# A change to a kernel

A Trainium2 kernel in Tile for eight cores. Each change is traced through the code before it is run; then its result is given, and at the end why.

## The inputs

From the reference program:

~~~python
kernel_name = 'mk_conv_seq_d1_conv_nhwc128_465bcd'
~~~

The reference program's inputs, by name, type and shape, before any split over the cores:

~~~text
x: bfloat16 [16, 64, 128, 128]
L0_conv_wq: bfloat16 [128, 128]
L0_conv_bq: bfloat16 [128]
L0_conv_wk: bfloat16 [128, 128]
L0_conv_bk: bfloat16 [128]
L0_conv_wv: bfloat16 [128, 128]
L0_conv_bv: bfloat16 [128]
L0_conv_wo: bfloat16 [128, 128]
L0_conv_bo: bfloat16 [128]
L0_conv_w1: bfloat16 [128, 512]
L0_conv_b1: bfloat16 [512]
L0_conv_w2: bfloat16 [512, 128]
L0_conv_b2: bfloat16 [128]
L0_conv_ln1_g: bfloat16 [128]
L0_conv_ln1_b: bfloat16 [128]
L0_conv_ln2_g: bfloat16 [128]
L0_conv_ln2_b: bfloat16 [128]
~~~

## The kernel

This version passes the check below.

~~~python
from contextlib import ExitStack
import concourse.bass as bass
import concourse.tile as tile
from concourse import mybir
from concourse.libnrt import PhysicalAddress, get_dma_mask_from_physical, logical_to_physical_core_id
from concourse.masks import make_identity
F32 = mybir.dt.float32
BF = mybir.dt.bfloat16
ACTF = mybir.ActivationFunctionType
ALU = mybir.AluOpType
AX = mybir.AxisListType
EPS = 1e-5
NSEQ = 128
GS = 4
NG = NSEQ // GS
NSB = 11
CHUNKS = [2] * 10 + [1] + [1] * NSB
NCH = len(CHUNKS)
CSTART = [sum(CHUNKS[:i]) for i in range(NCH)]
CHUNK_OF = [c for c in range(NCH) for _ in range(CHUNKS[c])]
def input_shard_spec():
    return {}
def exact_pass(env):
    tc, nc = env["tc"], env["nc"]
    x, out_rows, mm, psS = env["x"], env["out_rows"], env["mm"], env["psS"]
    wq, wk, wv, bqf, ident = env["wq"], env["wk"], env["wv"], env["bqf"], env["ident"]
    woC, Cm, boC, meanc, W1a, G, w2C = (env[k] for k in ("woC", "Cm", "boC", "meanc", "W1a", "G", "w2C"))
    g2b, l2b = env["g2b"], env["l2b"]
    with tc.tile_pool(name="exact", bufs=1) as fb:
        epsc = fb.tile([128, 1], F32, name="epsc")
        nc.vector.memset(epsc[:], EPS)
        m96 = fb.tile([128, 128], BF, name="m96")
        nc.vector.memset(m96[:], 0.0)
        nc.vector.memset(m96[:, 96:97], 1.0 / 128)
        with tc.For_i(0, 8 * NSEQ * 128, 128) as i:
            xs = fb.tile([128, 128], BF, name="xs")
            nc.sync.dma_start(out=xs[:], in_=x[bass.ds(i, 128), :])
            pt = mm(BF)
            nc.tensor.transpose(pt[:, 0:128], xs[:], ident[:])
            xc = fb.tile([128, 128], BF, name="xc")
            nc.vector.tensor_copy(xc[:], pt[:, 0:128])
            qk = fb.tile([128, 4, 128], BF, name="qk")
            pq = mm(F32, (128, 4, 128))
            nc.tensor.matmul(pq[:, 0, :], wq[:], xc[:], start=True, stop=True)
            nc.tensor.matmul(pq[:, 1, :], wk[:], xc[:], start=True, stop=True)
            nc.vector.tensor_scalar(out=qk[:, 0, :], in0=pq[:, 0, :], scalar1=bqf[:, 0:1], scalar2=None, op0=ALU.add)
            nc.vector.tensor_copy(qk[:, 1, :], pq[:, 1, :])
            pq2 = mm(F32, (128, 4, 128))
            nc.tensor.matmul(pq2[0:112, 0, :], wq[:, 16:128], xc[:], start=True, stop=True)
            nc.tensor.matmul(pq2[0:112, 1, :], wk[:, 16:128], xc[:], start=True, stop=True)
            nc.vector.tensor_scalar(out=qk[0:112, 2, :], in0=pq2[0:112, 0, :], scalar1=bqf[0:112, 1:2], scalar2=None, op0=ALU.add)
            nc.vector.tensor_copy(qk[0:112, 3, :], pq2[0:112, 1, :])
            pv = mm()
            nc.tensor.matmul(pv[:, 0:128], xc[:], wv[:], start=True, stop=True)
            v = fb.tile([128, 128], BF, name="v")
            nc.vector.tensor_copy(v[:], pv[:, 0:128])
            S = [psS.tile([128, 2, 512], F32, name=n) for n in ("SA", "SB")]
            for eo in range(2):
                for j in range(4):
                    r = slice(32 * j, 32 * j + 16)
                    nc.tensor.matmul(S[j // 2][:, j % 2, eo * 128:(eo + 1) * 128], qk[r, 2 * eo, :], qk[r, 2 * eo + 1, :],
                                     start=True, stop=True, tile_position=(32 * j, 0))
            P = fb.tile([128, 8, 128], BF, name="P")
            mx = fb.tile([128, 8], F32, name="mx")
            nb = fb.tile([128, 8], F32, name="nb")
            for j in range(4):
                nc.vector.tensor_reduce(out=mx[:, 2 * j:2 * j + 2], in_=S[j // 2][:, j % 2, 0:256].rearrange("p (e n) -> p e n", e=2), axis=AX.X, op=ALU.max)
            nc.vector.tensor_scalar(out=nb[:], in0=mx[:], scalar1=-0.25, scalar2=None, op0=ALU.mult)
            for h in range(8):
                j, eo = h // 2, h % 2
                nc.scalar.activation(P[:, h, :], S[j // 2][:, j % 2, eo * 128:(eo + 1) * 128], ACTF.Exp, scale=0.25, bias=nb[:, h:h + 1])
            D = fb.tile([128, 8, 1], F32, name="D")
            nc.vector.tensor_reduce(out=D[:, :, 0], in_=P[:], axis=AX.X, op=ALU.add)
            rc = fb.tile([128, 8, 1], F32, name="rc")
            nc.vector.reciprocal(rc[:], D[:])
            PT = fb.tile([128, 8, 128], BF, name="PT")
            for q in range(2):
                pp = mm(BF)
                for h in range(4):
                    nc.tensor.transpose(pp[:, h * 128:(h + 1) * 128], P[:, q * 4 + h, :], ident[:])
                nc.vector.tensor_copy(PT[:, q * 4:q * 4 + 4, :].rearrange("p h n -> p (h n)"), pp[:])
            po = mm()
            for h in range(8):
                nc.tensor.matmul(po[:, h * 16:(h + 1) * 16], PT[:, h, :], v[:, h * 16:(h + 1) * 16], start=True, stop=True)
            On = fb.tile([128, 8, 16], BF, name="On")
            nc.vector.tensor_tensor(out=On[:], in0=po[:, 0:128].rearrange("p (h d) -> p h d", h=8), in1=rc[:].to_broadcast([128, 8, 16]), op=ALU.mult)
            pot = mm(BF)
            nc.tensor.transpose(pot[:, 0:128], On[:].rearrange("p h d -> p (h d)"), ident[:])
            OT = fb.tile([128, 128], BF, name="OT")
            nc.vector.tensor_copy(OT[:], pot[:, 0:128])
            py = mm()
            nc.tensor.matmul(py[:, 0:128], woC[:, 0, :], OT[:], start=True, stop=False)
            nc.tensor.matmul(py[:, 0:128], Cm[:], xc[:], start=False, stop=True)
            yc = fb.tile([128, 128], BF, name="yc")
            nc.vector.tensor_scalar(out=yc[:], in0=py[:, 0:128], scalar1=boC[:], scalar2=None, op0=ALU.add)
            sq = fb.tile([128, 128], BF, name="sq")
            nc.vector.tensor_tensor(out=sq[:], in0=yc[:], in1=yc[:], op=ALU.mult)
            pr = mm()
            nc.tensor.matmul(pr[:, 0:128], m96[:], sq[:], start=True, stop=True)
            nc.tensor.matmul(pr[:, 128:129], sq[:], meanc[:], start=True, stop=True)
            ln = fb.tile([128, 128], F32, name="ln")
            nc.scalar.activation(ln[96:97, :], pr[96:97, 0:128], ACTF.Ln, bias=epsc[96:97, :])
            nc.scalar.activation(yc[96:97, :], ln[96:97, :], ACTF.Exp, scale=0.5)
            e2 = fb.tile([128, 1], F32, name="e2")
            nc.vector.tensor_scalar(out=e2[:], in0=pr[:, 128:129], scalar1=EPS, scalar2=EPS * EPS, op0=ALU.mult, op1=ALU.add)
            pf = mm(F32, (128, 4, 128))
            for f in range(4):
                nc.tensor.matmul(pf[:, f, :], W1a[:, f * 128:(f + 1) * 128], yc[:], start=True, stop=True)
            hT = fb.tile([128, 4, 128], BF, name="hT")
            nc.scalar.activation(hT[:], pf[:], ACTF.Relu)
            pz = mm()
            nc.tensor.matmul(pz[:, 0:128], yc[:], G[:], start=True, stop=False)
            for f in range(4):
                nc.tensor.matmul(pz[:, 0:128], hT[:, f, :], w2C[:, f, :], start=False, stop=(f == 3))
            st = fb.tile([128, 6], F32, name="st")
            mv = fb.tile([128, 2], F32, name="mv")
            nc.vector.bn_stats(st[:], pz[:, 0:128])
            nc.vector.bn_aggr(mv[:], st[:])
            v2 = fb.tile([128, 1], F32, name="v2")
            nc.vector.tensor_tensor(out=v2[:], in0=mv[:, 1:2], in1=e2[:], op=ALU.add)
            lv = fb.tile([128, 1], F32, name="lv")
            nc.scalar.activation(lv[:], v2[:], ACTF.Ln)
            r2 = fb.tile([128, 1], F32, name="r2")
            nc.scalar.activation(r2[:], lv[:], ACTF.Exp, scale=-0.5)
            z1 = fb.tile([128, 128], BF, name="z1")
            nc.vector.scalar_tensor_tensor(out=z1[:], in0=pz[:, 0:128], scalar=r2[:], in1=g2b[:, 0, :], op0=ALU.mult, op1=ALU.mult)
            z2 = fb.tile([128, 128], BF, name="z2")
            nc.vector.tensor_tensor(out=z2[:], in0=z1[:], in1=l2b[:, 0, :], op=ALU.add)
            nc.sync.dma_start(out=out_rows[bass.ds(i, 128), :], in_=z2[:])
def kernel(tc, ins, outs):
    nc = tc.nc
    w = {k.replace("L0_conv_", ""): v for k, v in ins.items()}
    x = w["x"][:, :, :, :].flatten().rearrange("(n m) -> n m", m=128)
    out_rows = outs[0][:, :, :, :].flatten().rearrange("(n m) -> n m", m=128)
    out = outs[0][:, :, :, :].flatten().rearrange("(r n m) -> r n m", r=8, m=128)
    land = [nc.dram_tensor(f"land{c}", [7, CHUNKS[c] * GS * 128, 128], BF) for c in range(NCH - NSB)]
    dd = [nc.dram_tensor(f"dd{g}", [512], BF) for g in range(NG)]
    with (
        tc.tile_pool(name="const", bufs=1) as const,
        tc.tile_pool(name="work", bufs=2) as work,
        tc.tile_pool(name="deep", bufs=6) as deep,
    ):
        nc.scalar.preload_act_table_set("natural_log_exp_and_others")
        xT = const.tile([128, NSEQ * 128], BF, name="xT")
        def xload(a, b):
            for arm in tc.SwitchCoreId([mybir.EngineType.SP], n=128):
                o = (arm.logical % 8) * NSEQ * 128
                nc.sync.dma_start_transpose(out=xT[:, a:b], in_=x[o + a:o + b, :])
        xload(0, 512)
        xload(512, 2048)
        def load(name, src, shape):
            t = const.tile(shape, BF, name=name)
            nc.scalar.dma_start(out=t[:], in_=src)
            return t
        wq = load("wq_s", w["wq"][:, :], [128, 128])
        wk = load("wk_s", w["wk"][:, :], [128, 128])
        bqc = const.tile([128, 2], BF, name="bqc")
        nc.vector.memset(bqc[:], 0.0)
        nc.gpsimd.dma_start(out=bqc[:, 0:1], in_=w["bq"][:].rearrange("(p o) -> p o", o=1))
        nc.gpsimd.dma_start(out=bqc[0:112, 1:2], in_=w["bq"][16:128].rearrange("(p o) -> p o", o=1))
        wv = load("wv_s", w["wv"][:, :], [128, 128])
        bqf = const.tile([128, 2], F32, name="bqf")
        nc.vector.tensor_copy(bqf[:], bqc[:])
        NV = 3
        Vx = [const.tile([128, GS, 8, 17], BF, name=f"Vx{i}") for i in range(NV)]
        for v in Vx:
            nc.gpsimd.memset(v[:, :, :, 16:17], 1.0)
        nhalf = const.tile([128, 4], F32, name="nhalf")
        nc.gpsimd.memset(nhalf[:], -0.5)
        phalf = const.tile([128, 4], F32, name="phalf")
        nc.gpsimd.memset(phalf[:], 0.5)
        vecs = const.tile([128, 128], BF, name="vecs")
        nc.vector.memset(vecs[:], 0.0)
        ident = const.tile([128, 128], BF, name="ident")
        make_identity(nc, ident[:])
        for i, n in enumerate(["bv", "bo", "ln1_g", "ln1_b", "b2"]):
            nc.gpsimd.dma_start(out=vecs[i:i + 1, :], in_=w[n][:].rearrange("(o m) -> o m", o=1))
        g2b = const.tile([128, 1, 128], BF, name="g2b")
        nc.gpsimd.dma_start(out=g2b[:, 0, :], in_=w["ln2_g"][:].rearrange("(o m) -> o m", o=1).to_broadcast([128, 128]))
        l2b = const.tile([128, 1, 128], BF, name="l2b")
        nc.gpsimd.dma_start(out=l2b[:, 0, :], in_=w["ln2_b"][:].rearrange("(o m) -> o m", o=1).to_broadcast([128, 128]))
        Cm = const.tile([128, 128], BF, name="Cm")
        nc.vector.tensor_scalar(out=Cm[:], in0=ident[:], scalar1=-1.0 / 128, scalar2=None, op0=ALU.add)
        meanc = const.tile([128, 1], BF, name="meanc")
        nc.vector.memset(meanc[:], 1.0 / 128)
        e96 = const.tile([1, 128], BF, name="e96")
        nc.vector.memset(e96[:], 0.0)
        nc.vector.memset(e96[:, 96:97], 1.0)
        onesr = const.tile([128, 128], BF, name="onesr")
        nc.vector.memset(onesr[:], 1.0)
        Z96 = const.tile([128, 128], BF, name="Z96")
        nc.vector.memset(Z96[:], 0.0)
        woC = const.tile([128, 1, 128], BF, name="woC")
        w2C = const.tile([128, 4, 128], BF, name="w2C")
        W1a = const.tile([128, 512], BF, name="W1a")
        G = const.tile([128, 128], BF, name="G")
        boC = const.tile([128, 1], F32, name="boC")
        cols = const.tile([128, 128], BF, name="cols")
        colf = const.tile([128, 8], F32, name="colf")
        AT = const.tile([128, 128], BF, name="AT")
        negg = const.tile([128, 1], F32, name="negg")
        def center(t, src, n):
            s = const.tile([128, n], F32, name=f"csum{n}")
            nc.vector.tensor_reduce(out=s[:], in_=src, axis=AX.X, op=ALU.add)
            nc.vector.tensor_scalar(out=s[:], in0=s[:], scalar1=1.0 / 128, scalar2=None, op0=ALU.mult)
            nc.vector.tensor_tensor(out=t[:], in0=src, in1=s[:].rearrange("p (n o) -> p n o", o=1).to_broadcast([128, n, 128]), op=ALU.subtract)
        landS = [const.tile([128, 7, 2, 2, 128], BF, name=f"landS{i}") for i in range(NSB)]
        flags = const.tile([128, 8, 2], F32, name="flags")
        nc.gpsimd.memset(flags[:], 1.0)
        mine = const.tile([128, 2], F32, name="mine")
        shared = [flags[:]] + [t[:] for t in land] + [t[:] for t in landS]
        rcps = const.tile([128, NG * 2, 16], F32, name="rcps")
        with (
            tc.tile_pool(name="psS", bufs=1, space=bass.MemoryType.PSUM) as psS,
            tc.tile_pool(name="psM", bufs=1, space=bass.MemoryType.PSUM) as psM,
        ):
            bank = {"O1": 0, "Q": 1, "K": 2, "Zb": 3}
            turn = [0]
            def mm(dt=F32, shape=(128, 512), slot=None):
                if slot is None:
                    k = turn[0] % 4
                    turn[0] += 1
                else:
                    k = bank[slot]
                return psM.tile(list(shape), dt, name=f"mm{k}", tag=f"mm{k}")
            def plan_banks():
                B = bank
                B["F0"] = B["V"] = B["Za"] = B["O1"]
                B["Y"] = B["T"] = B["Q"]
                B["F1"] = B["F2"] = B["K"]
                B["O0"] = B["F3"] = B["Zb"]
            def next_banks():
                B = bank
                B["O1"], B["Q"], B["K"] = B["Q"], B["K"], B["O1"]
                plan_banks()
            plan_banks()
            T = {}
            def qk(g):
                xg = xT[:, g * 512:(g + 1) * 512]
                QK = work.tile([128, 2, 512], BF, name="QK", bufs=4)
                Qp = mm(slot="Q")
                nc.tensor.matmul(Qp[:], wq[:], xg, start=True, stop=True)
                Kp = mm(slot="K")
                nc.tensor.matmul(Kp[:], wk[:], xg, start=True, stop=True)
                nc.vector.tensor_scalar(out=QK[:, 0, :], in0=Qp[:], scalar1=bqf[:, 0:1], scalar2=None, op0=ALU.add)
                nc.vector.tensor_copy(QK[:, 1, :], Kp[:])
                QKs = work.tile([128, 2, 512], BF, name="QKs", bufs=4)
                nc.sync.dma_start(out=QKs[0:112, :, :], in_=QK[16:128, :, :])
                T["QK", g] = (QK, QKs)
            def qk_first():
                xg = xT[:, 0:512]
                QK = work.tile([128, 2, 512], BF, name="QK", bufs=4)
                QKs = work.tile([128, 2, 512], BF, name="QKs", bufs=4)
                ps = [mm() for _ in range(4)]
                nc.tensor.matmul(ps[0][:], wq[:], xg, start=True, stop=True)
                nc.tensor.matmul(ps[1][:], wk[:], xg, start=True, stop=True)
                nc.tensor.matmul(ps[2][0:112, :], wq[:, 16:128], xg, start=True, stop=True)
                nc.tensor.matmul(ps[3][0:112, :], wk[:, 16:128], xg, start=True, stop=True)
                nc.vector.tensor_scalar(out=QK[:, 0, :], in0=ps[0][:], scalar1=bqf[:, 0:1], scalar2=None, op0=ALU.add)
                nc.scalar.copy(QK[:, 1, :], ps[1][:])
                nc.vector.tensor_scalar(out=QKs[0:112, 0, :], in0=ps[2][0:112, :], scalar1=bqf[0:112, 1:2], scalar2=None, op0=ALU.add)
                nc.scalar.copy(QKs[0:112, 1, :], ps[3][0:112, :])
                T["QK", 0] = (QK, QKs)
            def prep1a():
                pt = mm(BF)
                nc.tensor.transpose(pt[:, 0:128], vecs[:], ident[:])
                nc.vector.tensor_copy(cols[:], pt[:, 0:128])
                nc.vector.tensor_copy(colf[:], pt[:, 0:8])
                center(woC, wo[:].rearrange("p (n m) -> p n m", n=1), 1)
            def prep1b():
                p3 = mm()
                nc.tensor.matmul(p3[:, 0:1], woC[:, 0, :], cols[:, 0:1], start=True, stop=False)
                nc.tensor.matmul(p3[:, 0:1], Cm[:], cols[:, 1:2], start=False, stop=True)
                nc.vector.tensor_copy(boC[:], p3[:, 0:1])
            def prep2a():
                nc.vector.tensor_scalar(out=AT[:], in0=ident[:], scalar1=colf[:, 2:3], scalar2=None, op0=ALU.mult)
                nc.vector.tensor_scalar(out=negg[:], in0=colf[:, 2:3], scalar1=-1.0, scalar2=None, op0=ALU.mult)
                nc.vector.tensor_scalar(out=AT[96:97, :], in0=onesr[96:97, :], scalar1=negg[96:97, 0:1], scalar2=None, op0=ALU.mult)
                nc.vector.tensor_copy(AT[:, 96:97], cols[:, 3:4])
                nc.vector.tensor_copy(Z96[:, 96:97], cols[:, 4:5])
            def prep2b():
                p1 = mm()
                nc.tensor.matmul(p1[:], AT[:], w1[:], start=True, stop=False)
                nc.tensor.matmul(p1[:], e96[:], b1row[:], start=False, stop=True)
                nc.vector.tensor_copy(W1a[:], p1[:])
                p2 = mm()
                nc.tensor.matmul(p2[:, 0:128], AT[:], Cm[:], start=True, stop=False)
                nc.tensor.matmul(p2[:, 0:128], Z96[:], Cm[:], start=False, stop=True)
                nc.vector.tensor_copy(G[:], p2[:, 0:128])
            def vproj(g):
                Vp = mm(slot="V")
                for s in range(GS):
                    nc.tensor.matmul(Vp[:, s * 128:(s + 1) * 128], xT[:, g * 512 + s * 128:g * 512 + (s + 1) * 128], wv[:], start=True, stop=True)
                V = Vx[g % NV]
                nc.vector.tensor_copy(V[:, :, :, 0:16], Vp[:].rearrange("p (s h d) -> p s h d", s=GS, h=8))
            def scores(g, u):
                QK, QKs = T["QK", g]
                S = [psS.tile([128, 2, 512], F32, name=n) for n in ("SA", "SB")]
                groups = ((0, 1, 2, 3),) if g >= 5 else ((0, 1), (2, 3))
                for js in groups:
                    for eo in range(2):
                        for sq in range(2):
                            src = QK if eo == 0 else QKs
                            tc0 = (u * 2 + sq) * 128
                            for j in js:
                                r = slice(32 * j, 32 * j + 16)
                                nc.tensor.matmul(S[j // 2][:, j % 2, (sq * 2 + eo) * 128:(sq * 2 + eo + 1) * 128],
                                                 src[r, 1, tc0:tc0 + 128], src[r, 0, tc0:tc0 + 128],
                                                 start=True, stop=True, tile_position=(32 * j, 0))
                P = work.tile([128, 4, 512], BF, name="P")
                T["S", g, u] = S
                T["P", g, u] = P
            def expo(g, u, hf):
                nc.scalar.activation(T["P", g, u][:, 2 * hf:2 * hf + 2, :], T["S", g, u][hf][:], ACTF.Exp, scale=0.25)
            def av(g, u):
                P = T.pop(("P", g, u))
                V = Vx[g % NV]
                Ot = mm(slot=f"O{u}")
                O = Ot[:, 0:272].rearrange("p (s h d) -> p s h d", s=2, h=8)
                for sq in range(2):
                    for h in range(8):
                        j, eo = h // 2, h % 2
                        nc.tensor.matmul(O[:, sq, h, :], P[:, j, (sq * 2 + eo) * 128:(sq * 2 + eo + 1) * 128],
                                         V[:, u * 2 + sq, h, :], start=True, stop=True)
                T["O", g, u] = Ot
                return Ot
            def rcp(g, u):
                O = T["O", g, u][:, 0:272].rearrange("p (s h d) -> p s h d", s=2, h=8)
                rc = rcps[:, g * 2 + u, :].rearrange("p (s h o) -> p s h o", s=2, o=1)
                nc.vector.reciprocal(rc, O[:, :, :, 16:17])
            def norm(g, u):
                O = T.pop(("O", g, u))[:, 0:272].rearrange("p (s h d) -> p s h d", s=2, h=8)
                rc = rcps[:, g * 2 + u, :].rearrange("p (s h o) -> p s h o", s=2, o=1)
                if u == 0:
                    T["On", g] = work.tile([128, 4, 8, 16], BF, name="On")
                nc.vector.tensor_tensor(out=T["On", g][:, 2 * u:2 * u + 2], in0=O[:, :, :, 0:16], in1=rc.to_broadcast([128, 2, 8, 16]), op=ALU.mult)
            def transp(g):
                OTp = mm(BF, slot="T")
                On = T.pop(("On", g))
                for s in range(4):
                    nc.tensor.transpose(OTp[:, s * 128:(s + 1) * 128], On[:, s, :, :].rearrange("p h d -> p (h d)"), ident[:])
                OTs = work.tile([128, 512], BF, name="OTs")
                nc.vector.tensor_copy(OTs[:], OTp[:])
                T["OT", g] = OTs
            def ystage(g):
                OTs = T.pop(("OT", g))
                Yp = mm(slot="Y")
                nc.tensor.matmul(Yp[:], woC[:, 0, :], OTs[:], start=True, stop=False)
                nc.tensor.matmul(Yp[:], Cm[:], xT[:, g * 512:(g + 1) * 512], start=False, stop=True)
                yc = deep.tile([128, 512], BF, name="yc")
                nc.vector.tensor_scalar(out=yc[:], in0=Yp[:], scalar1=boC[:], scalar2=None, op0=ALU.add)
                T["yc", g] = yc
            def sqr(g):
                yc = T["yc", g]
                sqT = work.tile([128, 512], BF, name="sqT")
                nc.gpsimd.tensor_tensor(out=sqT[:], in0=yc[:], in1=yc[:], op=ALU.mult)
                T["sq", g] = sqT
            def var1(g, Ot):
                sqT = T.pop(("sq", g))
                T["vr", g] = Ot
                for ue in range(4):
                    b = (ue // 2) * 256 + ue % 2
                    nc.tensor.matmul(Ot[:, 480 + ue:481 + ue], sqT[:, b:b + 255:2], meanc[:], start=True, stop=True)
            def v1ev(g):
                Ot = T.pop(("vr", g))
                v1 = deep.tile([128, 4], F32, name="v1", bufs=9)
                nc.vector.tensor_scalar(out=v1[:], in0=Ot[:, 480:484], scalar1=EPS, scalar2=None, op0=ALU.add)
                T["v1", g] = v1
            def sd_pow(g):
                sd = deep.tile([128, 4], BF, name="sd")
                if T["m"] < NG:
                    nc.gpsimd.tensor_tensor(out=sd[:], in0=T["v1", g][:], in1=phalf[:], op=ALU.pow)
                else:
                    lnv = deep.tile([128, 4], F32, name="lnv")
                    nc.scalar.activation(lnv[:], T["v1", g][:], ACTF.Ln)
                    nc.scalar.activation(sd[:], lnv[:], ACTF.Exp, scale=0.5)
                T["sd", g] = sd
            def sd_store(g):
                sd = T.pop(("sd", g))
                nc.sync.dma_start(out=dd[g][:].rearrange("(u p e) -> p u e", p=128, e=2), in_=sd[:].rearrange("p (u e) -> p u e", e=2))
            def sd_load(g):
                nc.sync.dma_start(out=T["yc", g][96:97, :], in_=dd[g][:].rearrange("(o n) -> o n", o=1))
            def ff1(g, fs):
                yc = T["yc", g]
                if fs[0] == 0:
                    T["h", g] = work.tile([128, 4, 512], BF, name="hT", bufs=3)
                for f in fs:
                    Fp = mm(slot=f"F{f}")
                    nc.tensor.matmul(Fp[:], W1a[:, f * 128:(f + 1) * 128], yc[:], start=True, stop=True)
                    T["F", g, f] = Fp
            def relu(g, fs):
                for f in fs:
                    nc.scalar.activation(T["h", g][:, f, :], T.pop(("F", g, f))[:], ACTF.Relu)
            def ff1_wide(g):
                yc = T["yc", g]
                T["h", g] = work.tile([128, 4, 512], BF, name="hT", bufs=3)
                for hf, n in enumerate(("SA", "SB")):
                    F = psS.tile([128, 2, 512], F32, name=n)
                    for k in range(2):
                        f = 2 * hf + k
                        nc.tensor.matmul(F[:, k, :], W1a[:, f * 128:(f + 1) * 128], yc[:], start=True, stop=True)
                    T["W", g, hf] = F
            def relu_wide(g):
                for hf in range(2):
                    nc.scalar.activation(T["h", g][:, 2 * hf:2 * hf + 2, :], T.pop(("W", g, hf))[:], ACTF.Relu)
            def zmm(g):
                yc, hT = T.pop(("yc", g)), T.pop(("h", g))
                Z = mm(F32, (128, 4, 128))
                for ue in range(4):
                    b = (ue // 2) * 256 + ue % 2
                    nc.tensor.matmul(Z[:, ue, :], yc[:, b:b + 255:2], G[:], start=True, stop=False)
                    for f in range(4):
                        nc.tensor.matmul(Z[:, ue, :], hT[:, f, b:b + 255:2], w2C[:, f, :], start=False, stop=(f == 3))
                T["Zp", g] = Z
            def zhalf(g, k):
                yc, hT = T["yc", g], T["h", g]
                Z = mm(F32, (128, 4, 128), "Za" if k == 0 else "Zb")
                for ue in (2 * k, 2 * k + 1):
                    b = k * 256 + ue % 2
                    nc.tensor.matmul(Z[:, ue, :], yc[:, b:b + 255:2], G[:], start=True, stop=False)
                    for f in range(4):
                        nc.tensor.matmul(Z[:, ue, :], hT[:, f, b:b + 255:2], w2C[:, f, :], start=False, stop=(f == 3))
                if k == 0:
                    T["zst", g] = (deep.tile([128, 4, 6], F32, name="st"), work.tile([128, 4, 128], BF, name="zg"))
                else:
                    del T["yc", g], T["h", g]
                st, zg = T["zst", g]
                for ue in (2 * k, 2 * k + 1):
                    nc.vector.bn_stats(st[:, ue, :], Z[:, ue, :])
                nc.vector.tensor_tensor(out=zg[:, 2 * k:2 * k + 2, :], in0=Z[:, 2 * k:2 * k + 2, :], in1=g2b[:].to_broadcast([128, 2, 128]), op=ALU.mult)
                if k == 1:
                    mv = deep.tile([128, 4, 2], F32, name="mv")
                    for ue in range(4):
                        nc.vector.bn_aggr(mv[:, ue, :], st[:, ue, :])
                    v2 = deep.tile([128, 4], F32, name="v2")
                    nc.vector.scalar_tensor_tensor(out=v2[:], in0=T.pop(("v1", g))[:], scalar=EPS, in1=mv[:, :, 1], op0=ALU.mult, op1=ALU.add)
                    T["Z", g] = (zg, v2)
                    del T["zst", g]
            def zstat(g):
                Z = T.pop(("Zp", g))
                st = deep.tile([128, 4, 6], F32, name="st")
                mv = deep.tile([128, 4, 2], F32, name="mv")
                for ue in range(4):
                    nc.vector.bn_stats(st[:, ue, :], Z[:, ue, :])
                for ue in range(4):
                    nc.vector.bn_aggr(mv[:, ue, :], st[:, ue, :])
                v2 = deep.tile([128, 4], F32, name="v2")
                nc.vector.scalar_tensor_tensor(out=v2[:], in0=T.pop(("v1", g))[:], scalar=EPS, in1=mv[:, :, 1], op0=ALU.mult, op1=ALU.add)
                T["Z", g] = (Z, v2)
            def zlate(g):
                Z, v2 = T.pop(("Z", g))
                lv = deep.tile([128, 4], F32, name="lv")
                nc.scalar.activation(lv[:], v2[:], ACTF.Ln)
                r2 = deep.tile([128, 4, 1], F32, name="r2")
                nc.scalar.activation(r2[:, :, 0], lv[:], ACTF.Exp, scale=-0.5)
                zb = work.tile([128, 4, 128], BF, name="zb")
                for ue in range(4):
                    nc.vector.scalar_tensor_tensor(out=zb[:, ue, :], in0=Z[:, ue, :], scalar=r2[:, ue, :], in1=g2b[:, 0, :], op0=ALU.mult, op1=ALU.mult)
                T["Z", g] = (zb, None)
            def rstd(g):
                zg, v2 = T["Z", g]
                r2 = deep.tile([128, 4, 1], F32, name="r2")
                nc.gpsimd.tensor_tensor(out=r2[:, :, 0], in0=v2[:], in1=nhalf[:], op=ALU.pow)
                T["r2", g] = r2
            def fin(g):
                zg, v2 = T.pop(("Z", g))
                if v2 is not None:
                    r2 = T.pop(("r2", g))
                    zb = work.tile([128, 4, 128], BF, name="zb")
                    nc.gpsimd.tensor_tensor(out=zb[:], in0=zg[:], in1=r2[:].to_broadcast([128, 4, 128]), op=ALU.mult)
                else:
                    zb = zg
                c = CHUNK_OF[g]
                n = CHUNKS[c]
                if g == CSTART[c]:
                    T["stage"] = work.tile([128, n * 2, 2, 128], BF, name="stage", bufs=6)
                stage = T["stage"]
                gi = (g - CSTART[c]) * 2
                nc.gpsimd.tensor_tensor(out=stage[:, gi:gi + 2, :, :].rearrange("p u e m -> p (u e) m"), in0=zb[:], in1=l2b[:].to_broadcast([128, 4, 128]), op=ALU.add)
                if g == CSTART[c] + n - 1:
                    send(c, stage)
            def orows(rs, c):
                a = CSTART[c] * GS * 128
                return out[rs, a:a + CHUNKS[c] * GS * 128]
            pend = []
            def send_flags():
                nc.vector.tensor_reduce(out=mine[:, 0:1], in_=rcps[:], axis=AX.XY, op=ALU.max)
                nc.vector.tensor_reduce(out=mine[:, 1:2], in_=rcps[:], axis=AX.XY, op=ALU.min)
                for arm in tc.SwitchCoreId([mybir.EngineType.Pool], n=128):
                    rank = arm.logical % 8
                    node = arm.node_id_4
                    if rank == 0:
                        tot = 0
                        for r in range(1, 8):
                            src = logical_to_physical_core_id(arm.logical + r, node, trn_type="TRN2")
                            tot += bin(get_dma_mask_from_physical(src, arm.pa.phys)).count("1")
                        cc.wait_inc(cc.sems[NCH], tot, acquire=[flags[:]])
                    else:
                        dst = logical_to_physical_core_id(arm.logical - rank, node, trn_type="TRN2")
                        pa = PhysicalAddress.from_phys(dst, node_id=node)
                        mask = get_dma_mask_from_physical(arm.pa.phys, dst)
                        cc.remote_dma(flags[:, rank, :], mine[:], remote_sem=cc.sems[NCH], pid=pa.pnc, routing_id=pa.rid, dma_engine_mask=mask)
            okf = const.tile([128, 4], F32, name="okf")
            okb = const.tile([128, 1], BF, name="okb")
            onec = const.tile([128, 1], BF, name="onec")
            nc.gpsimd.memset(onec[:], 1.0)
            badi = const.tile([1, 1], mybir.dt.int32, name="badi")
            def combine_flags():
                nc.vector.tensor_copy(flags[:, 0, :], mine[:])
                nc.vector.tensor_reduce(out=okf[:, 0:1], in_=flags[:, :, 0], axis=AX.X, op=ALU.max)
                nc.vector.tensor_reduce(out=okf[:, 1:2], in_=flags[:, :, 1], axis=AX.X, op=ALU.min)
                nc.vector.tensor_scalar(out=okf[:, 2:3], in0=okf[:, 0:1], scalar1=1e30, scalar2=None, op0=ALU.is_le)
                nc.vector.tensor_scalar(out=okf[:, 3:4], in0=okf[:, 1:2], scalar1=1e-30, scalar2=None, op0=ALU.is_ge)
                nc.vector.tensor_tensor(out=okb[:], in0=okf[:, 2:3], in1=okf[:, 3:4], op=ALU.mult)
                ps = mm()
                nc.tensor.matmul(ps[0:1, 0:1], okb[:], onec[:], start=True, stop=True)
                nc.vector.tensor_scalar(out=badi[:], in0=ps[0:1, 0:1], scalar1=127.5, scalar2=None, op0=ALU.is_lt)
            def send(c, stage):
                k = c - (NCH - NSB)
                landing = land[c] if k < 0 else landS[k]
                for arm in tc.SwitchCoreId([mybir.EngineType.Pool], n=128):
                    rank = arm.logical % 8
                    node = arm.node_id_4
                    if rank == 0:
                        if c == 0:
                            cc.wait_entry_barrier(synchronizes=shared)
                        tot = 0
                        for r in range(1, 8):
                            src = logical_to_physical_core_id(arm.logical + r, node, trn_type="TRN2")
                            tot += bin(get_dma_mask_from_physical(src, arm.pa.phys)).count("1")
                        cc.wait_inc(cc.sems[c], tot, acquire=[landing[:]])
                    else:
                        dst = logical_to_physical_core_id(arm.logical - rank, node, trn_type="TRN2")
                        pa = PhysicalAddress.from_phys(dst, node_id=node)
                        mask = get_dma_mask_from_physical(arm.pa.phys, dst)
                        d = land[c][rank - 1].rearrange("(u p e) m -> p u e m", p=128, e=2) if k < 0 else landS[k][:, rank - 1]
                        cc.remote_dma(d, stage[:], remote_sem=cc.sems[c], pid=pa.pnc, routing_id=pa.rid, dma_engine_mask=mask)
                t = T["m"] + 0.5
                pend.append((t, orows(0, c).rearrange("(u p e) m -> p u e m", p=128, e=2), stage[:]))
                if k < 0:
                    for r in range(1, 8):
                        pend.append((t + 1, orows(r, c), land[c][r - 1]))
                else:
                    for u in range(2):
                        pend.append((t + 0.5, orows(slice(1, 8), c).rearrange("r (u p e) m -> u p r (e m)", p=128, e=2)[u], landS[k][:, :, u].rearrange("p r e m -> p r (e m)")))
            def pump(k, eng=None):
                todo = []
                while pend and len(todo) < k and pend[0][0] <= T["m"]:
                    todo.append(pend.pop(0))
                if not todo:
                    return
                pool = False
                for arm in tc.SwitchCoreId([mybir.EngineType.Pool if pool else mybir.EngineType.SP], n=128):
                    if arm.logical % 8 == 0:
                        for _, o, i in todo:
                            (nc.gpsimd if pool else nc.sync).dma_start(out=o, in_=i)
            def ok(g):
                return 0 <= g < NG
            with ExitStack() as es:
                with tc.manual_schedule():
                    qk_first()
                    wo = load("wo_s", w["wo"][:, :], [128, 128])
                    w1 = load("w1_s", w["w1"][:, :], [128, 512])
                    w2 = load("w2_s", w["w2"][:, :].rearrange("(f p) m -> p f m", p=128), [128, 4, 128])
                    b1row = load("b1row", w["b1"][:].rearrange("(o m) -> o m", o=1), [1, 512])
                    vproj(0)
                    qk(1)
                    for m in range(0, NG):
                        T["m"] = m
                        if m < 7:
                            xload((m + 1) * 2048, (m + 2) * 2048)
                        if m == 6:
                            cc = es.enter_context(tc.collective(replica_groups=[list(range(8))], shared_outs=shared, sems=NCH + 1))
                        scores(m, 0)
                        expo(m, 0, 0)
                        if ok(m - 6): relu(m - 6, (3,))
                        expo(m, 0, 1)
                        Ot = av(m - 1, 1) if ok(m - 1) else None
                        if ok(m - 3): var1(m - 3, Ot)
                        if ok(m - 1): rcp(m - 1, 1)
                        if ok(m - 3): v1ev(m - 3)
                        if ok(m - 1): norm(m - 1, 1)
                        if ok(m - 8): fin(m - 8)
                        if ok(m - 3): sd_pow(m - 3)
                        if ok(m - 4): sd_load(m - 4)
                        if ok(m + 2): qk(m + 2)
                        if ok(m - 5): ff1(m - 5, (0,))
                        if ok(m - 5): relu(m - 5, (0,))
                        if ok(m - 3): sd_store(m - 3)
                        pump(2)
                        if ok(m - 7): zhalf(m - 7, 1)
                        if ok(m - 2): ystage(m - 2)
                        if ok(m - 7): rstd(m - 7)
                        if ok(m - 2): sqr(m - 2)
                        scores(m, 1)
                        expo(m, 1, 0)
                        if ok(m - 5): ff1(m - 5, (1,))
                        if ok(m - 5): relu(m - 5, (1,))
                        expo(m, 1, 1)
                        if ok(m + 1): vproj(m + 1)
                        av(m, 0)
                        rcp(m, 0)
                        norm(m, 0)
                        if ok(m - 1): transp(m - 1)
                        if ok(m - 5): ff1(m - 5, (2,))
                        if ok(m - 5): relu(m - 5, (2,))
                        if ok(m - 6): zhalf(m - 6, 0)
                        if ok(m - 5): ff1(m - 5, (3,))
                        T["m"] = m + 0.5
                        pump(3)
                        next_banks()
                        if m == 0:
                            prep1a()
                        if m == 1:
                            prep1b()
                        if m == 2:
                            prep2a()
                        if m == 3:
                            prep2b()
                        if m == 4:
                            center(w2C, w2[:], 4)
                    def tick():
                        T["m"] += 1
                    L = NG - 1
                    T["m"] = NG
                    relu(L - 5, (3,))
                    Ot = av(L, 1)
                    var1(L - 2, Ot)
                    rcp(L, 1)
                    v1ev(L - 2)
                    norm(L, 1)
                    fin(L - 7)
                    sd_pow(L - 2)
                    sd_load(L - 3)
                    sd_store(L - 2)
                    pump(1)
                    zhalf(L - 6, 1)
                    ystage(L - 1)
                    sqr(L - 1)
                    transp(L)
                    rstd(L - 6)
                    fin(L - 6)
                    ff1_wide(L - 4)
                    relu_wide(L - 4)
                    ystage(L)
                    sqr(L)
                    zmm(L - 5)
                    sd_load(L - 2)
                    var1(L - 1, mm())
                    v1ev(L - 1)
                    sd_pow(L - 1)
                    sd_store(L - 1)
                    pump(2)
                    zstat(L - 5)
                    tick()
                    ff1_wide(L - 3)
                    relu_wide(L - 3)
                    zlate(L - 5)
                    zmm(L - 4)
                    var1(L, mm())
                    v1ev(L)
                    sd_load(L - 1)
                    sd_pow(L)
                    sd_store(L)
                    pump(2)
                    zstat(L - 4)
                    fin(L - 5)
                    pump(2)
                    tick()
                    ff1_wide(L - 2)
                    relu_wide(L - 2)
                    zlate(L - 4)
                    zmm(L - 3)
                    sd_load(L)
                    pump(9)
                    zstat(L - 3)
                    fin(L - 4)
                    for g in (L - 1, L):
                        tick()
                        ff1_wide(g)
                        relu_wide(g)
                        if g == L - 1:
                            send_flags()
                        zlate(g - 2)
                        zmm(g - 1)
                        zstat(g - 1)
                        pump(9)
                        fin(g - 2)
                    tick()
                    zlate(L - 1)
                    zmm(L)
                    zstat(L)
                    pump(9)
                    fin(L - 1)
                    tick()
                    zlate(L)
                    pump(9)
                    fin(L)
                    combine_flags()
                    tick()
                    pump(9)
                    tick()
                    pump(9)
            bad = nc.values_load(badi[0:1, 0:1], min_val=0, max_val=1)
            with tc.If(bad != 0):
                exact_pass(locals())
~~~

## The check

Each version is built for the chip and then run in the instruction-level simulator with its race detector on. The run must end, and the outputs must be finite and agree with the reference within bounds. A version can fail by a data race, a semaphore race, a deadlock, NaN or inf, wrong values, a read of memory that it has not written, or a refusal by the build. The simulator fills memory that was never written with NaN and refuses most reads of bytes that still belong to an earlier tile. Tile gives a tile its slot at its first write; tiles of one tag take their slots in the order in which the code first writes them, while other ready work may be reordered; a deadlock over slots is found when the kernel is built.

## Change 1, to the kernel above

~~~diff
--- before.py
+++ after.py
@@ -235,6 +235,12 @@
                 plan_banks()
             plan_banks()
             T = {}
+            def k_on_act(g):
+                return g >= 8 and g % 2 == 0
+            def k_act(g):
+                if k_on_act(g):
+                    QK, Kp = T.pop(("Kp", g))
+                    nc.scalar.copy(QK[:, 1, :], Kp[:])
             def qk(g):
                 xg = xT[:, g * 512:(g + 1) * 512]
                 QK = work.tile([128, 2, 512], BF, name="QK", bufs=4)
@@ -243,10 +249,15 @@
                 Kp = mm(slot="K")
                 nc.tensor.matmul(Kp[:], wk[:], xg, start=True, stop=True)
                 nc.vector.tensor_scalar(out=QK[:, 0, :], in0=Qp[:], scalar1=bqf[:, 0:1], scalar2=None, op0=ALU.add)
-                nc.vector.tensor_copy(QK[:, 1, :], Kp[:])
+                if k_on_act(g):
+                    T["Kp", g] = (QK, Kp)
+                else:
+                    nc.vector.tensor_copy(QK[:, 1, :], Kp[:])
                 QKs = work.tile([128, 2, 512], BF, name="QKs", bufs=4)
+                T["QK", g] = (QK, QKs)
+            def qk_shift(g):
+                QK, QKs = T["QK", g]
                 nc.sync.dma_start(out=QKs[0:112, :, :], in_=QK[16:128, :, :])
-                T["QK", g] = (QK, QKs)
             def qk_first():
                 xg = xT[:, 0:512]
                 QK = work.tile([128, 2, 512], BF, name="QK", bufs=4)
@@ -327,13 +338,12 @@
             def rcp(g, u):
                 O = T["O", g, u][:, 0:272].rearrange("p (s h d) -> p s h d", s=2, h=8)
                 rc = rcps[:, g * 2 + u, :].rearrange("p (s h o) -> p s h o", s=2, o=1)
-                nc.vector.reciprocal(rc, O[:, :, :, 16:17])
+                nc.vector.tensor_copy(rc, O[:, :, :, 16:17])
             def norm(g, u):
                 O = T.pop(("O", g, u))[:, 0:272].rearrange("p (s h d) -> p s h d", s=2, h=8)
-                rc = rcps[:, g * 2 + u, :].rearrange("p (s h o) -> p s h o", s=2, o=1)
                 if u == 0:
                     T["On", g] = work.tile([128, 4, 8, 16], BF, name="On")
-                nc.vector.tensor_tensor(out=T["On", g][:, 2 * u:2 * u + 2], in0=O[:, :, :, 0:16], in1=rc.to_broadcast([128, 2, 8, 16]), op=ALU.mult)
+                nc.vector.tensor_tensor(out=T["On", g][:, 2 * u:2 * u + 2], in0=O[:, :, :, 0:16], in1=O[:, :, :, 16:17].to_broadcast([128, 2, 8, 16]), op=ALU.divide)
             def transp(g):
                 OTp = mm(BF, slot="T")
                 On = T.pop(("On", g))
@@ -429,13 +439,16 @@
                     nc.vector.bn_stats(st[:, ue, :], Z[:, ue, :])
                 nc.vector.tensor_tensor(out=zg[:, 2 * k:2 * k + 2, :], in0=Z[:, 2 * k:2 * k + 2, :], in1=g2b[:].to_broadcast([128, 2, 128]), op=ALU.mult)
                 if k == 1:
+                    del T["zst", g]
+                    T["st", g] = (st, zg)
+            def zvar(g):
+                    st, zg = T.pop(("st", g))
                     mv = deep.tile([128, 4, 2], F32, name="mv")
                     for ue in range(4):
                         nc.vector.bn_aggr(mv[:, ue, :], st[:, ue, :])
                     v2 = deep.tile([128, 4], F32, name="v2")
                     nc.vector.scalar_tensor_tensor(out=v2[:], in0=T.pop(("v1", g))[:], scalar=EPS, in1=mv[:, :, 1], op0=ALU.mult, op1=ALU.add)
                     T["Z", g] = (zg, v2)
-                    del T["zst", g]
             def zstat(g):
                 Z = T.pop(("Zp", g))
                 st = deep.tile([128, 4, 6], F32, name="st")
@@ -565,6 +578,7 @@
                     b1row = load("b1row", w["b1"][:].rearrange("(o m) -> o m", o=1), [1, 512])
                     vproj(0)
                     qk(1)
+                    qk_shift(1)
                     for m in range(0, NG):
                         T["m"] = m
                         if m < 7:
@@ -572,32 +586,35 @@
                         if m == 6:
                             cc = es.enter_context(tc.collective(replica_groups=[list(range(8))], shared_outs=shared, sems=NCH + 1))
                         scores(m, 0)
+                        if ok(m - 6): relu(m - 6, (3,))
                         expo(m, 0, 0)
-                        if ok(m - 6): relu(m - 6, (3,))
                         expo(m, 0, 1)
                         Ot = av(m - 1, 1) if ok(m - 1) else None
-                        if ok(m - 3): var1(m - 3, Ot)
                         if ok(m - 1): rcp(m - 1, 1)
-                        if ok(m - 3): v1ev(m - 3)
                         if ok(m - 1): norm(m - 1, 1)
                         if ok(m - 8): fin(m - 8)
-                        if ok(m - 3): sd_pow(m - 3)
                         if ok(m - 4): sd_load(m - 4)
                         if ok(m + 2): qk(m + 2)
+                        if ok(m - 3): var1(m - 3, Ot)
+                        if ok(m - 3): v1ev(m - 3)
+                        if ok(m - 3): sd_pow(m - 3)
                         if ok(m - 5): ff1(m - 5, (0,))
                         if ok(m - 5): relu(m - 5, (0,))
+                        if ok(m + 2): k_act(m + 2)
+                        if ok(m + 2): qk_shift(m + 2)
                         if ok(m - 3): sd_store(m - 3)
                         pump(2)
                         if ok(m - 7): zhalf(m - 7, 1)
                         if ok(m - 2): ystage(m - 2)
-                        if ok(m - 7): rstd(m - 7)
-                        if ok(m - 2): sqr(m - 2)
                         scores(m, 1)
                         expo(m, 1, 0)
                         if ok(m - 5): ff1(m - 5, (1,))
                         if ok(m - 5): relu(m - 5, (1,))
                         expo(m, 1, 1)
                         if ok(m + 1): vproj(m + 1)
+                        if ok(m - 7): zvar(m - 7)
+                        if ok(m - 7): rstd(m - 7)
+                        if ok(m - 2): sqr(m - 2)
                         av(m, 0)
                         rcp(m, 0)
                         norm(m, 0)
@@ -635,6 +652,7 @@
                     sd_store(L - 2)
                     pump(1)
                     zhalf(L - 6, 1)
+                    zvar(L - 6)
                     ystage(L - 1)
                     sqr(L - 1)
                     transp(L)
~~~

### Trace

1. The diff, hunk by hunk.
   - `k_on_act`/`k_act`: for even g >= 8, a ScalarE copy of `Kp` (bank K) into `QK[:, 1, :]`.
   - `qk`: parks `(QK, Kp)` for those g. The shift DMA becomes `qk_shift`.
   - `rcp`: stores the raw sums in `rcps`, as a copy in place of a reciprocal.
   - `norm`: divides `O[..., 0:16]` by `O[..., 16:17]` with no `rc`.
   - `zhalf`: loses its statistics tail, which moves to the new `zvar` (tags `mv`, `v2`).
   - Prologue: `qk_shift(1)`.
   - Loop: `relu(m-6,(3,))` goes ahead of `expo(m,0,0)`. `var1`, `v1ev` and `sd_pow` go after `qk(m+2)`. `k_act` and `qk_shift` go after `relu` f=0. `zvar`, `rstd` and `sqr` go after `vproj(m+1)`.
   - Tail: `zvar(L - 6)`.

2. Does the delayed K copy meet another tile in its bank? At m=6, `qk(8)` takes slots Q and K and leaves `T["Kp", 8]`. Next, `var1` writes the O1 tile, `ff1(1, (0,))` takes F0 = O1, `relu` empties it, and `k_act(8)` reads `Kp`. The next users of K are F1 and F2, after `scores(m, 1)`. `next_banks` permutes O1, Q and K only at the end of the trip. The bank's next writer therefore comes after its reader in program order. At m=7, g=9 is odd and VectorE copies it. At m=29, g=31 is odd, and for m=30 and 31 `ok(m + 2)` is false for `qk`, `k_act` and `qk_shift` alike. No entry is left over.

3. Is `QKs` written before it is read? For g=1 the prologue calls `qk_shift(1)`. For g=0 `qk_first` fills `QKs` itself. For g=2..31, `qk_shift(m+2)` follows both writes of `QK`, and the first read is `scores(g, 0)` two trips later. Live `QK` tiles at the write of g=m+2 are m, m+1 and m+2, within `bufs=4`. In `k_act` the source is fp32 PSUM and the destination bf16 SBUF, both legal for ScalarE. This closes.

4. Does the later `var1` still own its columns? `Ot` comes from `av(m-1, 1)` in slot O1. The intervening `qk(m+2)` takes Q and K: at m=3 the rotation is back to O1=0, Q=1, K=2, so the three are distinct. `norm` reads columns 0..271, and `var1` writes 480..483 with `start=True`. The Trainium skill's PSUM page says `first_mm` clears bits and not data, and no accumulation group is open in that bank. `v1ev` reads 480:484 before `ff1(m-5,(0,))` takes the same bank as F0. Tile orders the VectorE reads of `norm` against the later TensorE write. Closed by that placement.

5. Does `sd_pow` still precede its store? The sequence is `v1ev`, `sd_pow`, then `sd_store`. The matching `sd_load(g)` runs a trip later. The moved `sqr(m-2)` makes `sqT` in trip m, and `var1` pops it in trip m+1: two slots suffice, since `var1(m-3)` comes before `sqr(m-2)` in the trip. `yc` row 96 is overwritten by `sd_load` only at trip g+4, after `sqr` at g+2.

6. Does `zvar` find everything it pops? At m=7, `zhalf(0, 1)` sets `T["st", 0]`; `zvar(0)` pops it, along with `v1` of g=0, and sets `T["Z", 0]`; `rstd(0)` reads that; `fin(0)` comes at m=8. At m=31, `zvar(24)` runs. In the tail, `zhalf(25, 1)` is followed by `zvar(25)` and then `rstd(25)`, with L=31. The first half for 25 was made at m=31. `zg(g)` is written at trip g+6 and read by `fin` at g+8, ahead of the first write of `zg(g+2)` late in that trip. With `v1` at nine buffers and about five live, nothing waits on itself.

7. Does moving `relu(m-6,(3,))` before `expo(m,0,0)` hold it up wrongly? F3 was computed at the end of the previous trip, in bank Zb, and `relu` depends only on that. ScalarE runs the two in the new order, and neither needs the other. No cycle.

8. What do the flags now mean? `rcps` holds the sums, and the tests are `1e30` with `is_le` on the maximum and `1e-30` with `is_ge` on the minimum. The range is symmetric under reciprocal, so ordinary sums give `bad` = 0 as before. All 64 rows of `rcps` are still written before `send_flags`.

9. Are the operands of the new `norm` legal? `O` is a view of `T["O", g, u]`, which is `psM.tile(...)`, a PSUM tile. The call has `in0=O[:, :, :, 0:16]` and `in1=O[:, :, :, 16:17].to_broadcast([128, 2, 8, 16])`, so both tensor inputs are in PSUM. The former `in1` was `rc`, a slice of the SBUF tile `rcps`. The Trainium skill's PSUM page states that a VectorE instruction may take at most one tensor input from PSUM, and that given two the chip reads the second as zeros without an error.

10. Does an exemption apply? Pointer scalars do not count, but a `[128, 2, 8, 16]` broadcast in `in1` of `tensor_tensor` is a tensor stream, not a `[P, 1]` scalar. The other exemption covers MATCH pairs only. The case stays open and is met at the first `norm(0, 0)` in trip 0, and again in every trip and the tail.

11. What follows from it? Where the builder holds to the operand rule, it refuses the instruction before anything runs. Where it is let through and the chip's behaviour is followed, the divisor is zero and `On` gets inf or NaN. `rcp`, with a single PSUM input, still records healthy sums, so `exact_pass` would not be taken to repair the output. The printed lines do not show which of the two happens in this toolchain.

12. Weighing. The moves of `var1`, `zvar`, `k_act` and `qk_shift` all close on bank and slot order. The fault is the second PSUM operand of `norm`, present on every schedule. A breach of this operand rule is likely met first at the build, so a refusal is the leading forecast, with inf in the output next. A pass remains possible if neither the build nor the simulator enforces the limit.

Verdict before the run: the build refuses it (chance of passing: 25 in 100).

### Result

The version was refused by the build.

~~~text
AssertionError: tensor_tensor: in0 and in1 cannot both be in PSUM; an instruction reads at most one non-scalar input from PSUM (copy one to SBUF first)
~~~

## Trying a fix

Step 9 found this fault: the message's `in0` and `in1` are the two slices of the PSUM view `O` in `norm`. The divisor can come from SBUF; `rcp` already copies the same sums to `rcps`, so `norm` can divide by that slice without another copy.

~~~diff
--- before.py
+++ after.py
@@ -344,5 +344,6 @@
                 if u == 0:
                     T["On", g] = work.tile([128, 4, 8, 16], BF, name="On")
-                nc.vector.tensor_tensor(out=T["On", g][:, 2 * u:2 * u + 2], in0=O[:, :, :, 0:16], in1=O[:, :, :, 16:17].to_broadcast([128, 2, 8, 16]), op=ALU.divide)
+                rc = rcps[:, g * 2 + u, :].rearrange("p (s h o) -> p s h o", s=2, o=1)
+                nc.vector.tensor_tensor(out=T["On", g][:, 2 * u:2 * u + 2], in0=O[:, :, :, 0:16], in1=rc.to_broadcast([128, 2, 8, 16]), op=ALU.divide)
             def transp(g):
                 OTp = mm(BF, slot="T")
~~~

Only `in0` stays in PSUM, and every `norm` follows the `rcp` that fills its own row of `rcps`, so the refusal should go. No tile or byte is added. The build stopped before the rest of the change was tested: `ALU.divide` in a VectorE `tensor_tensor` may be unsupported, and the moved `var1`, `k_act` and `zvar` may hide an ordering fault. The trace closes those moves, so a pass is likelier than not. Chance of passing: 82 in 100.

The patched version stopped with an error in the simulator.

~~~text
concourse.bass_interp.WorkerFailure: Worker process crashed during simulation: 1 (exit code 1), 2 (exit code 1), 3 (exit code 1), 4 (exit code 1), 5 (exit code 1), 6 (exit code 1), 7 (exit code 1), 8 (exit code 1)
Worker 1 raised NotImplementedError: DVE TensorTensor wait:S[DVE_88]>=18 out=[dt.bfloat16@On_690_set:[[512, 128], [1, 256]]] in=[dt.float32@mm3_672_set:[[512, 128], [17, 16], [1, 16]], dt.float32@rcps_435_set:[[1024, 128], [1, 16], [0, 16]]] op=AluOpType.divide  layer=timed_kernel: divide has no VectorE implementation on trn2 (neuron-cc rejects it); use GpSimd
(The other workers' errors are in this exception's `raised`, and on stderr.)
~~~

### A second try, on top of the first

The run shows that the first patch cured the PSUM refusal, and another fault of the same line, hidden by it, now shows. Worker 1's instruction reads `mm3` and `rcps` and writes `On`, so it is `norm`, and its `op=AluOpType.divide` has no VectorE implementation on trn2. Change 1 set `op=ALU.divide`. The message's suggestion, GpSimd, does not fit here, because `O` lies in PSUM, which GpSimd cannot read. A repair can supply the same quotient with VectorE operations that exist: a reciprocal of column 16 into `rcps`, then a multiply. `rcp` is the right place, since it already runs before each `norm`, and its copy served the division. No other printed line uses `ALU.divide`. The rest of the change, its new schedule, stays.

~~~diff
--- before.py
+++ after.py
@@ -339,5 +339,5 @@
                 O = T["O", g, u][:, 0:272].rearrange("p (s h d) -> p s h d", s=2, h=8)
                 rc = rcps[:, g * 2 + u, :].rearrange("p (s h o) -> p s h o", s=2, o=1)
-                nc.vector.tensor_copy(rc, O[:, :, :, 16:17])
+                nc.vector.reciprocal(rc, O[:, :, :, 16:17])
             def norm(g, u):
                 O = T.pop(("O", g, u))[:, 0:272].rearrange("p (s h d) -> p s h d", s=2, h=8)
@@ -345,5 +345,5 @@
                     T["On", g] = work.tile([128, 4, 8, 16], BF, name="On")
                 rc = rcps[:, g * 2 + u, :].rearrange("p (s h o) -> p s h o", s=2, o=1)
-                nc.vector.tensor_tensor(out=T["On", g][:, 2 * u:2 * u + 2], in0=O[:, :, :, 0:16], in1=rc.to_broadcast([128, 2, 8, 16]), op=ALU.divide)
+                nc.vector.tensor_tensor(out=T["On", g][:, 2 * u:2 * u + 2], in0=O[:, :, :, 0:16], in1=rc.to_broadcast([128, 2, 8, 16]), op=ALU.mult)
             def transp(g):
                 OTp = mm(BF, slot="T")
~~~

`rcp` and `norm` now hold the operations of the version that passed, with one PSUM input each, and the flag bounds see reciprocals as they did there. The build completed in the last run, so no slot deadlock was found. What remains untested is the new order of `relu(m-6,(3,))`, `var1`, `v1ev`, `sd_pow`, `k_act`, `qk_shift`, `zvar`, `rstd` and `sqr`: a race or a stale read could appear later in the simulation. Bank and slot order close in the trace, so a pass is strongly expected. Chance of passing: 93 in 100.

The patched version passed the check.

The pass confirms the single-PSUM-input form, and that the new order of `var1`, `k_act`, `qk_shift`, `zvar` and `sqr` holds in the simulator; it tests no hunk alone, and the patched version was not run on a chip. The two patches together cure both faults: the first the refused operand, the second the missing operation. They add no order beyond that of the passing kernel. The second gives up the division by raw sums: `norm` again depends on the reciprocal in `rcps`, and the flags see reciprocals.

## Why change 1 failed

Two rules decide the case. The first, one non-scalar PSUM input for each VectorE instruction, is on the Trainium skill's PSUM page; the SBUF slice `rc` kept to it before the change. The second comes from the simulator: VectorE has no divide on trn2. The refusal at the build hid it. The pair of `nc.vector.reciprocal` and `ALU.mult` had met both rules. GpSimd, which the message offers, has no PSUM access.

On a chip. The build refuses this version, so no program exists and nothing reaches a chip.

The trace in hindsight. The forecast of a refusal was right. Step 9 decided it, and step 10 ruled out the scalar exemption. The result settles the doubt left in step 11, whether the builder enforces the limit.

What the trace left out is the operation itself: steps 9 to 11 examine where the two operands lie and never ask whether VectorE can run `ALU.divide`. Moving the divisor to SBUF was therefore not enough. The last sentence of step 12 is false for the same reason: with the operand limit unenforced, the simulator would still have stopped at the divide, so no pass was possible. It would have stopped there too before the inf or NaN that steps 11 and 12 expect in the output. Steps 4 and 5 hold on their counts: three calls of `next_banks` restore O1=0, Q=1, K=2, and `sqr(m-2)` in trip m makes the tile that `var1(m-3)` pops a trip later. The patched version keeps these moves and passes.

To carry over. When a change rewrites a VectorE instruction with two tensor inputs, such as `tensor_tensor`, trace both inputs to their pools, since only one non-scalar input may be in PSUM and a broadcast view still counts; then check separately that the engine implements the new `op`, because the first refusal can hide the second.
